# A change to a kernel

A Trainium2 kernel in raw Bass. Each change is traced through the code before it is run; then its result is given, and at the end why.

## The inputs

From the reference program:

~~~python
kernel_name = 'mk_xattn_ffn_d1_seqx_r2_9add9e'
~~~

The reference program's inputs, by name, type and shape:

~~~text
x: float32 [8, 512, 1024]
ctx_2048: float32 [8, 512, 1024]
L0_xattn_time_decay: float32 [1024]
L0_xattn_time_first: float32 [1024]
L0_ffn_Wg: float32 [1024, 4]
L0_ffn_bg: float32 [4]
L0_ffn_W1: float32 [4, 1024, 4096]
L0_ffn_W2: float32 [4, 4096, 1024]
~~~

## The kernel

This version passes the check below. Parts that the changes do not touch are left out, as marked.

~~~python
from contextlib import ExitStack
import concourse.bass as bass
from concourse import mybir
P = 128
F32 = mybir.dt.float32
F32R = mybir.dt.float32r
BF16 = mybir.dt.bfloat16
U32 = mybir.dt.uint32
ALU = mybir.AluOpType
ACT = mybir.ActivationFunctionType
AX_X = mybir.AxisListType.X
LN_EPS = 1e-5
EXP_LN_TABLE = 6
TOPK = 2
def at_least(engine, semaphore, value):
    if isinstance(value, int) and value <= 0:
        return
    engine.wait_ge(semaphore, value)
def token_mixing(nc, x, v, time_decay, time_first, w_gate, b_gate, out, z_dram, logits, ident):
    B, T, C = x.shape
    TT = T // P
    CC = C // P
    E = w_gate.shape[1]
    HALF = 512
    XB = 3
    NOW = 3
    RING = 4
    x_dram = x.rearrange("b (t p) c -> b p t c", p=P)
    v_dram = v.rearrange("b (t p) c -> b p t c", p=P)
    out_dram = out.rearrange("b (t p) c -> b p t c", p=P)
    z_out_dram = z_dram.rearrange("(b t p) c -> b p t c", p=P, t=TT)
    with ExitStack() as ctx:
        def sb(name, shape, dt=F32):
            return ctx.enter_context(nc.sbuf_tensor(name, shape, dt))
        def ps(name, shape, dt=F32):
            return ctx.enter_context(nc.psum_tensor(name, shape, dt))
        def sem(name):
            return ctx.enter_context(nc.semaphore(name))
        x_sb = sb("x_sb", [P, XB, TT, C])
        v_sb = sb("v_sb", [P, 2, TT, C])
        ek = sb("ek", [P, 2, TT, C])
        x1_sb = sb("x1_sb", [P, TT, C])
        now = sb("now", [P, NOW, 2, T])
        dn = sb("dn", [P, RING, 2, T])
        recip = sb("recip", [P, 2, T])
        y_sb = sb("y_sb", [P, CC, T])
        z_sb = sb("z_sb", [P, TT, C])
        z_t = sb("z_t", [P, 2, CC, P])
        wg_sb = sb("wg_sb", [P, CC, E])
        bg_sb = sb("bg_sb", [P, E])
        td_sb = sb("td_sb", [P, CC])
        tf_sb = sb("tf_sb", [P, CC])
        decay = sb("decay", [P, CC])
        scale_a = sb("scale_a", [P, CC])
        scale_b = sb("scale_b", [P, CC])
        eps = sb("eps", [P, 1])
        two = sb("two", [P, 1])
        bn = sb("bn", [P, 2, TT, 2, 6])
        mv = sb("mv", [P, 2, TT, 2])
        ln_tmp = sb("ln_tmp", [P, 2, 7, TT])
        rstd = sb("rstd", [P, 2, TT])
        shift = sb("shift", [P, 2, TT])
        ps_dn = ps("ps_dn", [P, 2, 2, T])
        ps_y = ps("ps_y", [P, 2, HALF])
        ps_z = ps("ps_z", [P, HALF])
        ps_lg = ps("ps_lg", [P, HALF])
        x_in = [[sem(f"x_in{buf}_{t}") for t in range(TT)] for buf in range(XB)]
        v_in = [[sem(f"v_in{par}_{t}") for t in range(TT)] for par in range(2)]
        x1_out = sem("x1_out")
        z_out = sem("z_out")
        par_in = sem("par_in")
        eps_set = sem("eps_set")
        clipped = sem("clipped")
        dec_exp = sem("dec_exp")
        params_ready = sem("params_ready")
        ident_zero = sem("ident_zero")
        ident_ready = sem("ident_ready")
        bn_done = [sem("bn_in_done"), sem("bn_out_done")]
        mv_ready = [sem("mv_in_ready"), sem("mv_out_ready")]
        log_done = [sem("log_in_done"), sem("log_out_done")]
        seed_ready = [sem("seed_in_ready"), sem("seed_out_ready")]
        refine = sem("refine")
        ln_ready = [sem("ln_in_ready"), sem("ln_out_ready")]
        ek_ready = sem("ek_ready")
        ekv_ready = sem("ekv_ready")
# ... lines 86 to 91 stand in the diff
        recip_ready = sem("recip_ready")
        quot_ready = sem("quot_ready")
        factor_ready = sem("factor_ready")
        y_ready = sem("y_ready")
        yt_ready = sem("yt_ready")
        x1_ready = sem("x1_ready")
        z_ready = sem("z_ready")
        zt_ready = sem("zt_ready")
        zt_copied = sem("zt_copied")
        lg_done = sem("lg_done")
        zt_copied_dve = sem("zt_copied_dve")
        logits_out = sem("logits_out")
        IN, OUT = 0, 1
        def z_buffer(b):
            return ek[:, (B - 1) % 2] if b == B - 1 else z_sb[:]
        def late_bank(b, i):
            return ps_dn[:, i // 2 % 2 if b == B - 1 else 0, i % 2]
        def on_dve(b, i):
            return i < 4 if b == B - 2 else i % 2 == 1
        late_at = {}
        late = [(b, i) for b in (B - 2, B - 1) for i in range(CC)]
        for key in late:
            late_at[key] = sum(1 for other in late[:late.index(key) + 1] if on_dve(*other) == on_dve(*key))
        def wait_late(engine, b, i):
            if on_dve(b, i):
                engine.wait_ge(zt_copied_dve, late_at[b, i])
            else:
                engine.wait_ge(zt_copied, CC * (B - 2) + late_at[b, i])
# ... lines 120 to 130 stand in the diff
                    sp.dma_start(x_sb[:, b % XB, t], x_dram[b, :, t]).then_inc(x_in[b % XB][t], 16)
            def load_v(b):
                at_least(sp, dn_t_ready, CC * (b - 1))
                for t in range(TT):
                    sp.dma_start(v_sb[:, b % 2, t], v_dram[b, :, t]).then_inc(v_in[b % 2][t], 16)
            def store_x1(b):
                sp.wait_ge(x1_ready, 2 * TT * (b + 1))
                sp.dma_start(out_dram[b], x1_sb[:]).then_inc(x1_out, 16)
            def store_z(b):
                sp.wait_ge(z_ready, TT * (b + 1))
# ... lines 141 to 146 stand in the diff
                    load_v(b + 1)
                if b + 2 < B:
                    load_x(b + 2)
                if b:
                    store_x1(b - 1)
                    store_z(b - 1)
            store_x1(B - 1)
            store_z(B - 1)
            sp.wait_ge(x1_out, 16 * B)
            sp.wait_ge(z_out, 16 * B)
        @block.gpsimd
        def _(pool):
            nc.gpsimd.memset(ident[:], 0.0).then_inc(ident_zero, 1)
            pool.wait_ge(ident_zero, 1)
            nc.gpsimd.affine_select(out=ident[:], in_=ident[:], compare_op=ALU.not_equal, fill=1.0, base=0,
                                    pattern=[[-1, P]], channel_multiplier=1).then_inc(ident_ready, 1)
            def weigh_values(b, t):
                pool.wait_ge(ek_ready, TT * b + t + 1)
                pool.wait_ge(v_in[b % 2][t], 16 * (b // 2 + 1))
                nc.gpsimd.tensor_tensor(v_sb[:, b % 2, t], ek[:, b % 2, t], v_sb[:, b % 2, t],
                                        ALU.mult).then_inc(ekv_ready, 1)
            def quotient(b, c):
                pool.wait_ge(recip_ready, CC * b + c + 1)
                nc.gpsimd.tensor_tensor(dn[:, c % RING], dn[:, c % RING],
                                        recip[:, c % 2].unsqueeze(1).to_broadcast([P, 2, T]),
                                        ALU.mult).then_inc(quot_ready, 1)
            def correct(b, c):
                at_least(pool, yt_ready, 2 * TT * (b - 1) + TT * (c // TT + 1))
                pool.wait_ge(factor_ready, CC * b + c + 1)
                nc.gpsimd.tensor_tensor(y_sb[:, c], dn[:, c % RING, 0], dn[:, c % RING, 1],
                                        ALU.mult).then_inc(y_ready, 1)
            made = [0]
            def refined(side, b):
                def step(instruction):
                    made[0] += 1
                    instruction.then_inc(refine, 1)
                    pool.wait_ge(refine, made[0])
                seed, var_e, neg_mean, square, fix, half = (ln_tmp[:, side, k] for k in range(1, 7))
                pool.wait_ge(mv_ready[side], b + 1)
                nc.gpsimd.tensor_scalar(var_e, mv[:, side, :, 1], LN_EPS, None, ALU.add)
                step(nc.gpsimd.tensor_scalar(neg_mean, mv[:, side, :, 0], -1.0, None, ALU.mult))
                pool.wait_ge(seed_ready[side], b + 1)
                step(nc.gpsimd.tensor_tensor(square, seed, seed, ALU.mult))
                step(nc.gpsimd.tensor_tensor(fix, square, var_e, ALU.mult))
                step(nc.gpsimd.tensor_scalar(half, fix, -0.5, 1.5, ALU.mult, ALU.add))
                at_least(pool, (ek_ready, z_ready)[side], TT * b)
# ... lines 193 to 200 stand in the diff
                    quotient(b, c)
                    if b == 0 and c == 1:
                        refined(IN, 1)
                    if b and c == 4:
                        refined(OUT, b - 1)
                    if b + 2 < B and c == 6:
                        refined(IN, b + 2)
                    if b + 1 < B and c in weigh_after:
                        weigh_values(b + 1, weigh_after[c])
                    correct(b, c)
            refined(OUT, B - 1)
        @block.scalar
        def _(act):
# ... lines 214 to 226 stand in the diff
                nc.scalar.activation(ln_tmp[:, side, 0], mv[:, side, :, 1], ACT.Ln,
                                     bias=eps[:, 0:1]).then_inc(log_done[side], 1)
                act.wait_ge(log_done[side], b + 1)
                nc.scalar.activation(ln_tmp[:, side, 1], ln_tmp[:, side, 0], ACT.Exp,
                                     scale=-0.5).then_inc(seed_ready[side], 1)
            def exp_k(b, t):
                if t == 0:
                    act.wait_ge(ln_ready[IN], b + 1)
                    at_least(act, dn_t_ready, CC * (b - 1))
                nc.scalar.activation(ek[:, b % 2, t], x_sb[:, b % XB, t], ACT.Exp, bias=shift[:, IN, t:t + 1],
                                     scale=rstd[:, IN, t:t + 1]).then_inc(ek_ready, 1)
            def reciprocal(b, c):
                n = CC * b + c
                act.wait_ge(dn_ready, n + 1)
                at_least(act, quot_ready, n - 1)
                nc.scalar.activation(recip[:, c % 2], dn[:, c % RING, 0], ACT.Ln).then_inc(ln_den, 1)
                act.wait_ge(ln_den, n + 1)
                nc.scalar.activation(recip[:, c % 2], recip[:, c % 2], ACT.Exp, scale=-1.0).then_inc(recip_ready, 1)
            def factor(b, c):
                n = CC * b + c
                act.wait_ge(quot_ready, n + 1)
                nc.scalar.activation(dn[:, c % RING, 0], dn[:, c % RING, 0], ACT.Identity, bias=two[:, 0:1],
                                     scale=-1.0).then_inc(factor_ready, 1)
            def copy_z_t(b, i):
                t, h = i // 2, i % 2
                act.wait_ge(zt_ready, CC * b + i + 1)
                at_least(act, lg_done, TT * b + t - 1)
                nc.scalar.copy(z_t[:, t % 2, 4 * h:4 * h + 4].rearrange("p c n -> p (c n)"),
                               ps_z[:]).then_inc(zt_copied, 1)
            def scaled_now(b, c):
# ... lines 257 to 262 stand in the diff
                if t == 0:
                    act.wait_ge(ln_ready[OUT], b + 1)
                    if b != B - 1:
                        at_least(act, z_out, 16 * b)
                if b != B - 1:
                    at_least(act, zt_ready, CC * (b - 1) + 2 * t + 2)
                nc.scalar.activation(z_buffer(b)[:, t], x1_sb[:, t], ACT.Identity, bias=shift[:, OUT, t:t + 1],
                                     scale=rstd[:, OUT, t:t + 1]).then_inc(z_ready, 1)
            def batch(b):
                for c in range(CC):
                    before = (b, c - 1) if c else (b - 1, CC - 1)
                    after = (b, c + 1) if c + 1 < CC else (b + 1, 0)
                    if before[0] >= 0:
                        reciprocal(*before)
                    if c == 5 and b:
                        seed(OUT, b - 1)
                    if c == 7 and b + 2 < B:
                        seed(IN, b + 2)
                    if b == 0 and c == 2:
                        seed(IN, 1)
                    if after[0] < B:
                        scaled_now(*after)
                    if b == 0:
                        if 2 <= c <= 5:
                            exp_k(1, c - 2)
                    elif c < TT and b + 1 < B:
                        exp_k(b + 1, c)
                    if c in (6, 7) and b:
                        normalise(b - 1, 2 * (c - 6))
                    if before[0] >= 0:
                        factor(*before)
                    if c in (6, 7) and b:
                        normalise(b - 1, 2 * (c - 6) + 1)
                    if c == 7 and b and b != B - 1:
                        copy_z_t(b - 1, 0)
                    if c <= 6 and b >= 2:
                        copy_z_t(b - 2, c + 1)
# ... lines 300 to 305 stand in the diff
            def copy_late(b, i):
                act.wait_ge(zt_ready, CC * b + i + 1)
                at_least(act, lg_done, TT * b + i // 2 - 1)
                nc.scalar.copy(z_t[:, i // 2 % 2, 4 * (i % 2):4 * (i % 2) + 4].rearrange("p c n -> p (c n)"),
                               late_bank(b, i)).then_inc(zt_copied, 1)
            reciprocal(B - 1, CC - 1)
            factor(B - 1, CC - 1)
            copy_late(B - 2, 4)
            copy_late(B - 2, 5)
            seed(OUT, B - 1)
            copy_late(B - 2, 6)
            copy_late(B - 2, 7)
            normalise(B - 1, 0)
            normalise(B - 1, 1)
            copy_late(B - 1, 0)
            normalise(B - 1, 2)
            copy_late(B - 1, 2)
            normalise(B - 1, 3)
            copy_late(B - 1, 4)
            copy_late(B - 1, 6)
        @block.vector
# ... lines 327 to 335 stand in the diff
                for t in range(TT):
                    if h == 0:
                        dve.wait_ge(x_in[b % XB][t], 16 * (b // XB + 1))
                    stats_of(IN, x_sb[:, b % XB], t, h)
            def aggregate(side, b):
                dve.wait_ge(bn_done[side], 2 * TT * (b + 1))
                for t in range(TT):
                    last = nc.vector.bn_aggr(mv[:, side, t], bn[:, side, t].rearrange("p h s -> p (h s)"))
                last.then_inc(mv_ready[side], 1)
            def scan(b, c):
                n = CC * b + c
                dve.wait_ge(now_ready, n + 1)
                for k in range(2):
                    part = ps_dn[:, c % 2, k]
                    nc.vector.tensor_tensor_scan(part, decay[:, c:c + 1].to_broadcast([P, T]), part,
                                                 0.0, ALU.mult, ALU.add).then_inc(scan_done, 1)
            def combine(b, c):
# ... lines 353 to 359 stand in the diff
            def residual(b, h, t):
                i = TT * h + t
                cols = slice(h * HALF, (h + 1) * HALF)
                if i == 0:
                    at_least(dve, x1_out, 16 * b)
                if h == 0:
                    at_least(dve, z_ready, TT * (b - 1) + t + 1)
                dve.wait_ge(yt_ready, 2 * TT * b + i + 1)
                nc.vector.tensor_tensor(x1_sb[:, t, cols], x_sb[:, b % XB, t, cols], ps_y[:, i % 2],
                                        ALU.add).then_inc(x1_ready, 1)
            def output_stats(b, h):
                for t in range(TT):
                    dve.wait_ge(x1_ready, 2 * TT * b + TT * h + t + 1)
                    stats_of(OUT, x1_sb, t, h)
            def chunk(b, c):
                scan(b, c)
                combine(b, c)
            def batch(b):
                chunk(b, 0)
                if b:
                    residual(b - 1, 0, 2)
                    residual(b - 1, 0, 3)
                else:
                    input_stats(1, 0)
                chunk(b, 1)
                if b:
                    output_stats(b - 1, 0)
                else:
                    input_stats(1, 1)
                    aggregate(IN, 1)
                chunk(b, 2)
                if b:
                    residual(b - 1, 1, 0)
                    residual(b - 1, 1, 1)
                chunk(b, 3)
                if b:
                    residual(b - 1, 1, 2)
                    residual(b - 1, 1, 3)
                chunk(b, 4)
                if b:
                    output_stats(b - 1, 1)
                    aggregate(OUT, b - 1)
                chunk(b, 5)
                if b + 2 < B:
                    input_stats(b + 2, 0)
                chunk(b, 6)
                if b + 2 < B:
                    input_stats(b + 2, 1)
                    aggregate(IN, b + 2)
# ... lines 409 to 418 stand in the diff
            dve.wait_ge(params_ready, 1)
            for b in range(B):
                batch(b)
            def copy_late(b, i):
                dve.wait_ge(zt_ready, CC * b + i + 1)
                at_least(dve, lg_done, TT * b + i // 2 - 1)
                nc.vector.tensor_copy(z_t[:, i // 2 % 2, 4 * (i % 2):4 * (i % 2) + 4].rearrange("p c n -> p (c n)"),
                                      late_bank(b, i)).then_inc(zt_copied_dve, 1)
            residual(B - 1, 0, 2)
            copy_late(B - 2, 0)
            residual(B - 1, 0, 3)
            copy_late(B - 2, 1)
            output_stats(B - 1, 0)
            copy_late(B - 2, 2)
            copy_late(B - 2, 3)
            for t in range(TT):
                residual(B - 1, 1, t)
            output_stats(B - 1, 1)
            aggregate(OUT, B - 1)
            for i in range(1, CC, 2):
                copy_late(B - 1, i)
            dve.wait_ge(lg_done, TT * B)
            nc.vector.tensor_tensor(logits[:], ps_lg[:, 0:TT * B * E].rearrange("p (n e) -> p e n", e=E),
                                    bg_sb[:].unsqueeze(2).to_broadcast([P, E, TT * B]), ALU.add).then_inc(logits_out, 1)
            dve.wait_ge(logits_out, 1)
        @block.tensor
        def _(pe):
            pe.wait_ge(ident_ready, 1)
            pe.wait_ge(par_in, 64)
            def transpose_z(b, i):
                t, h = i // 2, i % 2
                pe.wait_ge(z_ready, TT * b + t + 1)
                at_least(pe, zt_copied, CC * b + i)
                for c in range(4):
                    last = nc.tensor.transpose(ps_z[:, c * P:(c + 1) * P],
                                               z_buffer(b)[:, t, (4 * h + c) * P:(4 * h + c + 1) * P], ident[:])
                last.then_inc(zt_ready, 1)
            def route(b, t):
                col = E * (TT * b + t)
                for h in range(2):
                    pe.wait_ge(zt_copied, CC * b + 2 * t + h + 1)
                    for c in range(4 * h, 4 * h + 4):
                        last = nc.tensor.matmul(ps_lg[:, col:col + E], z_t[:, t % 2, c], wg_sb[:, c],
                                                start=(c == 0), stop=(c == CC - 1))
                last.then_inc(lg_done, 1)
            def transpose_chunk(b, c):
                n = CC * b + c
                at_least(pe, dn_ready, n - 1)
                if c == 0:
# ... lines 468 to 476 stand in the diff
                last.then_inc(dn_t_ready, 1)
            def transpose_y(b, h, t):
                i = TT * h + t
                pe.wait_ge(y_ready, CC * b + CC // 2 * (h + 1))
                at_least(pe, x1_ready, 2 * TT * b + i - 1)
                for c in range(4):
                    last = nc.tensor.transpose(ps_y[:, i % 2, c * P:(c + 1) * P],
                                               y_sb[:, 4 * h + c, t * P:(t + 1) * P], ident[:])
                last.then_inc(yt_ready, 1)
            def batch(b):
                for c in range(CC):
                    if c + 1 < CC:
                        transpose_chunk(b, c + 1)
                    elif b + 1 < B:
                        transpose_chunk(b + 1, 0)
                    if c % 2 == 1 and b >= 2:
                        route(b - 2, c // 2)
                    if c == 7 and b and b != B - 1:
                        transpose_z(b - 1, 0)
                    if c <= 6 and b >= 2:
                        transpose_z(b - 2, c + 1)
                    if c in (1, 2) and b:
                        transpose_y(b - 1, 1, 2 * (c - 1))
                        transpose_y(b - 1, 1, 2 * (c - 1) + 1)
                    if c in (6, 7):
                        transpose_y(b, 0, 2 * (c - 6))
                        transpose_y(b, 0, 2 * (c - 6) + 1)
            transpose_chunk(0, 0)
            for b in range(B):
                batch(b)
            def transpose_late(b, i):
                pe.wait_ge(z_ready, TT * b + i // 2 + 1)
                if i == 0:
                    pe.wait_ge(dn_ready, CC * B if b == B - 1 else CC * B - 1)
                if b == B - 2 and i >= 2:
                    wait_late(pe, b, i - 2)
                elif b == B - 1 and i < 2:
                    wait_late(pe, B - 2, 6 + i)
                elif b == B - 1 and i >= 4:
                    wait_late(pe, b, i - 4)
                for c in range(4):
                    k = 4 * (i % 2) + c
                    last = nc.tensor.transpose(late_bank(b, i)[:, c * P:(c + 1) * P],
                                               z_buffer(b)[:, i // 2, k * P:(k + 1) * P], ident[:])
                last.then_inc(zt_ready, 1)
            def route_late(b, t):
                col = E * (TT * b + t)
                for c in range(CC):
                    if c % 4 == 0:
                        wait_late(pe, b, 2 * t + c // 4)
                    last = nc.tensor.matmul(ps_lg[:, col:col + E], z_t[:, t % 2, c], wg_sb[:, c],
                                            start=(c == 0), stop=(c == CC - 1))
                last.then_inc(lg_done, 1)
            for i in range(4):
                transpose_late(B - 2, i)
            route_late(B - 2, 0)
            for t in range(TT):
                transpose_y(B - 1, 1, t)
            transpose_late(B - 2, 4)
            transpose_late(B - 2, 5)
            route_late(B - 2, 1)
            transpose_late(B - 2, 6)
            transpose_late(B - 2, 7)
            route_late(B - 2, 2)
            route_late(B - 2, 3)
            transpose_late(B - 1, 0)
            transpose_late(B - 1, 1)
            for t in range(TT):
                if t + 1 < TT:
                    transpose_late(B - 1, 2 * t + 2)
                    transpose_late(B - 1, 2 * t + 3)
                route_late(B - 1, t)
def feed_forward(nc, w1, w2, z_dram, out_rows, logits, ident, h_dram, xt_dram):
    E, D, H = w1.shape
    N = z_dram.shape[0]
    NT = N // P
    CAP = N // E
    ST = CAP // P
    HALF = 512
    HT = ST // 2
# ... lines 557 to 580 left out
    with ExitStack() as ctx:
        def sb(name, shape, dt=F32, stack=ctx):
            return stack.enter_context(nc.sbuf_tensor(name, shape, dt))
        def sem(name):
            return ctx.enter_context(nc.semaphore(name))
# ... lines 586 to 657 left out
        before = sb("before", [P, P], BF16, start)
# ... lines 659 to 712 left out
        x_in = [sem(f"x_in{s}") for s in range(3)]
# ... lines 714 to 789 left out
        def _(sp):
# ... lines 791 to 803 left out
            def load_x(e, k, t):
                n = block_at(e, k, t)
                at_least(sp, x_t_done, n - 2)
                m = n - BLOCKS
                sp.dma_start(x_ring[:, m % 3], xt_dram[t, X_ORDER[k]]).then_inc(x_in[m % 3], 16)
# ... lines 809 to 910 left out
        def _(pool):
# ... lines 912 to 953 left out
            def gather(e, t):
                at_least(pool, staged, 32 * turn_of(e, t))
# ... lines 956 to 972 left out
            def h_sums(e, p):
                n = pair_of(e, p)
                h12, h22, h11, h21 = (hp[:, k] for k in range(4))
                at_least(pool, sums_out, 16 * n)
                if p == 0:
                    at_least(pool, scattered[2], 16 * HT * e)
# ... lines 979 to 1020 left out
            for e in range(E):
                for p in range(PAIRS):
                    if e + 1 < E and p >= 7 and p % 2 == 1:
                        t = (p - 7) // 2
                        if t < HT:
                            if t == 0:
                                for c in (0, 3):
                                    at_least(pool, scattered[c], 16 * HT * e)
# ... lines 1029 to 1036 left out
                for c in range(4):
                    at_least(pool, scattered[c], 16 * HT * e)
# ... lines 1039 to 1047 left out
        def _(act):
            def split_w(n, k):
                wait_w_source(act, n, k)
                nc.scalar.copy(w_ops[k][0][:], w_source(n, k)).then_inc(w_hi_done, 1)
            def split_x(e, k, t):
# ... lines 1053 to 1056 left out
                nc.scalar.copy(x_ops[k][0][:, :, t * P:(t + 1) * P],
                               x_bank(e, k, t)[:].rearrange("p (c n) -> p c n", n=P)).then_inc(x_hi_done, 1)
            def split_h(e, ml):
                act.wait_ge(h_in[ml % 4], 16 * (HALVES // 4 * e + ml // 4 + 1))
                nc.scalar.copy(h_slot[ml % 4][0][:], h_slot[ml % 4][1][:].bitcast(F32)).then_inc(h_hi_done, 1)
            def split_v(e, ml):
                g, i, q = half_of(ml)
                wait_v_source(act, e, g, i, q)
                nc.scalar.copy(v_slot[ml % 3][0][:], v_source(g, i)[:, 2 * q:2 * q + 2]).then_inc(v_hi_done, 1)
            def keep(n, j):
                k = (0, 1, 2)[j]
                at_least(act, combined, 3 * n)
                act.wait_ge(p1_mm, STEPS * n + k + 1)
                nc.scalar.copy(kept[:, j], bank[4 * (n % 2) + (0, 1, 0)[j]][:]).then_inc(kept_done, 1)
# ... lines 1071 to 1150 left out
            def evacuate(e, g, i, t):
# ... lines 1152 to 1166 left out
                nc.scalar.activation(quadrant[c][:, t], bank[(i % 2) * 4 + t][:], ACT.Copy,
                                     scale=weight[:, e, s:s + 1]).then_inc(y_act, 1)
# ... lines 1169 to 1202 left out
            nc.scalar.activation(expd[:], t0[:], ACT.Exp).then_inc(expd_ready, 1)
# ... lines 1204 to 1211 left out
        def _(dve):
# ... lines 1213 to 1219 left out
            for e in range(E - 1):
                last = tt(beats[:, e, e:], logits[:, e:e + 1].to_broadcast([P, E - 1 - e, NT]), logits[:, e + 1:],
# ... lines 1222 to 1225 left out
            then(tt(t0[:], logits[:], best[:].unsqueeze(1).to_broadcast([P, E, NT]), ALU.subtract))
# ... lines 1227 to 1244 left out
            then(tt(score[:], t1[:], best[:].unsqueeze(1).to_broadcast([P, E, NT]), ALU.mult))
# ... lines 1246 to 1252 left out
            with dve.Fori(0, ROUNDS) as i:
                done = base + SEARCH * i
                dve.wait_ge(step, done)
                tt(cand[:], cut[:].unsqueeze(2).to_broadcast([P, E, DIGIT]),
                   digits[:].unsqueeze(1).to_broadcast([P, E, DIGIT]), ALU.bitwise_or).then_inc(step, 1)
                dve.wait_ge(step, done + 1)
                tt(over[:], score[:].unsqueeze(2).to_broadcast([P, E, DIGIT - 1, NT]),
                   cand_f[:, :, 1:].unsqueeze(3).to_broadcast([P, E, DIGIT - 1, NT]), ALU.is_ge).then_inc(step, 1)
                dve.wait_ge(step, done + 2)
                with nc.allow_low_precision(reason="counts up to 32 are exact in bfloat16"):
# ... lines 1263 to 1273 left out
            cut_b = cut_f.unsqueeze(2).to_broadcast([P, E, NT])
# ... lines 1275 to 1281 left out
            for m, t in ((0, t0), (1, t1)):
                for e in range(E):
                    last = nc.vector.tensor_tensor_scan(t[:, e], ones[:, 0:1].to_broadcast([P, NT]),
# ... lines 1285 to 1291 left out
            need_b = need[:].unsqueeze(2).to_broadcast([P, E, NT])
# ... lines 1293 to 1303 left out
            def hot_operands(e, part, parts):
                j = slice(part * NT // parts, (part + 1) * NT // parts)
                n = NT // parts
                return (j, iota_f[:].unsqueeze(1).to_broadcast([P, n, P]),
                        slot_f[:, 0, e, j].unsqueeze(2).to_broadcast([P, n, P]))
# ... lines 1309 to 1311 left out
            def payloads(e, slot_hot, payload):
                then(tt(slot_hot[:], iota_f[:, 0:ST].unsqueeze(1).to_broadcast([P, NT, ST]),
                        slot_f[:, 1, e].unsqueeze(2).to_broadcast([P, NT, ST]), ALU.is_equal))
                tt(payload[:, :, 0], slot_hot[:], iota_f[:, 0:NT].unsqueeze(2).to_broadcast([P, NT, ST]), ALU.mult)
                tt(payload[:, :, 1], slot_hot[:], part_u[:].unsqueeze(2).to_broadcast([P, NT, ST]), ALU.mult)
                for k in range(3):
                    last = tt(payload[:, :, 2 + k], slot_hot[:],
                              limbs[:, k, e].unsqueeze(2).to_broadcast([P, NT, ST]), ALU.mult)
# ... lines 1320 to 1344 left out
            def w_sums(n):
# ... lines 1346 to 1349 left out
                at_least(dve, w_hi_done, STEPS * n)
                at_least(dve, w_lo_done, STEPS * n)
# ... lines 1352 to 1376 left out
            def combine(e, p, j):
                n = pair_of(e, p)
                k, b, part = ((3, 1, 2), (4, 0, 1), (5, 2, 0))[j]
                at_least(dve, pure_out, 16 * n)
                at_least(dve, h_sum_done, 4 * n)
                if p == 0:
                    at_least(dve, scattered[1], 16 * HT * e)
# ... lines 1384 to 1386 left out
            def pair(e, p):
# ... lines 1388 to 1394 left out
                def hot_part(part):
                    if making:
                        at_least(dve, slots_ready, ell)
# ... lines 1398 to 1521 left out
        def _(pe):
# ... lines 1523 to 1539 left out
            def transpose_x(e, k, t):
                n = block_at(e, k, t)
                if e:
                    m = n - BLOCKS
                    block = x_ring[:, m % 3]
                    pe.wait_ge(x_in[m % 3], 16 * (m // 3 + 1))
# ... lines 1546 to 1551 left out
                if e == 0:
                    at_least(pe, x_lo_done, n - 3)
# ... lines 1554 to 1663 left out
def build(nc, x, ctx_2048, L0_xattn_time_decay, L0_xattn_time_first, L0_ffn_Wg, L0_ffn_bg, L0_ffn_W1, L0_ffn_W2, out):
    B, T, C = x.shape
    E = L0_ffn_Wg.shape[1]
# ... lines 1667 to 1691 left out
~~~

## The check

Each version is built for the chip and then run in the instruction-level simulator with its race detector on. The run must end, and the outputs must be finite and agree with the reference within bounds. A version can fail by a data race, a semaphore race, a deadlock, NaN or inf, wrong values, a read of memory that it has not written, or a refusal by the build. The simulator fills memory that was never written with NaN and refuses most reads of bytes that still belong to an earlier tile.

## Change 1, to the kernel above

~~~diff
--- before.py
+++ after.py
@@ -86,6 +86,7 @@
         first_ekv = sem("first_ekv")
         dn_t_ready = sem("dn_t_ready")
         now_ready = sem("now_ready")
+        head_ready = sem("head_ready")
         scan_done = sem("scan_done")
         dn_ready = sem("dn_ready")
         ln_den = sem("ln_den")
@@ -120,11 +121,6 @@
         block = ctx.enter_context(nc.Block())
         @block.sync
         def _(sp):
-            with nc.allow_non_contiguous_dma(reason="per-channel parameters, a few KB"):
-                sp.dma_start(td_sb[:], time_decay.rearrange("(c p) -> p c", p=P)).then_inc(par_in, 16)
-                sp.dma_start(tf_sb[:], time_first.rearrange("(c p) -> p c", p=P)).then_inc(par_in, 16)
-            sp.dma_start(wg_sb[:], w_gate.rearrange("(c p) e -> p c e", p=P)).then_inc(par_in, 16)
-            sp.dma_start(bg_sb[:], b_gate.unsqueeze(0).to_broadcast([P, E])).then_inc(par_in, 16)
             def load_x(b):
                 for t in range(TT):
                     at_least(sp, x1_ready, 2 * TT * (b - XB) + TT + t + 1)
@@ -141,6 +137,11 @@
                 sp.dma_start(z_out_dram[b], z_buffer(b)).then_inc(z_out, 16)
             load_x(0)
             load_v(0)
+            with nc.allow_non_contiguous_dma(reason="per-channel parameters, a few KB"):
+                sp.dma_start(td_sb[:], time_decay.rearrange("(c p) -> p c", p=P)).then_inc(par_in, 16)
+                sp.dma_start(tf_sb[:], time_first.rearrange("(c p) -> p c", p=P)).then_inc(par_in, 16)
+            sp.dma_start(wg_sb[:], w_gate.rearrange("(c p) e -> p c e", p=P)).then_inc(par_in, 16)
+            sp.dma_start(bg_sb[:], b_gate.unsqueeze(0).to_broadcast([P, E])).then_inc(par_in, 16)
             load_x(1)
             for b in range(B):
                 if b + 1 < B:
@@ -193,8 +194,6 @@
                 step(nc.gpsimd.tensor_tensor(rstd[:, side], half, seed, ALU.mult))
                 nc.gpsimd.tensor_tensor(shift[:, side], neg_mean, rstd[:, side], ALU.mult).then_inc(ln_ready[side], 1)
             refined(IN, 0)
-            for t in range(TT // 2):
-                weigh_values(0, t)
             for b in range(B):
                 weigh_after = {2: 0, 3: 1, 4: 2, 5: 3} if b == 0 else {0: 0, 2: 1, 3: 2, 5: 3}
                 for c in range(CC):
@@ -214,13 +213,6 @@
             nc.scalar.add_instruction(mybir.InstLoadActFuncSet(
                 act_func_set_id=EXP_LN_TABLE, name=nc.get_next_instruction_name(),
                 engine=mybir.EngineType.Activation))
-            act.wait_ge(par_in, 64)
-            nc.scalar.activation(decay[:], td_sb[:], ACT.Exp).then_inc(dec_exp, 1)
-            act.wait_ge(clipped, 2)
-            nc.scalar.activation(scale_a[:], scale_a[:], ACT.Exp, scale=-1.0)
-            nc.scalar.activation(scale_b[:], scale_b[:], ACT.Exp)
-            act.wait_ge(dec_exp, 1)
-            nc.scalar.activation(decay[:], decay[:], ACT.Exp, scale=-1.0).then_inc(params_ready, 1)
             act.wait_ge(eps_set, 2)
             def seed(side, b):
                 act.wait_ge(mv_ready[side], b + 1)
@@ -257,6 +249,8 @@
                 n = CC * b + c
                 act.wait_ge(dn_t_ready, n + 1)
                 at_least(act, dn_ready, n - NOW + 1)
+                at_least(act, y_ready, n - RING + 1)
+                nc.scalar.copy(dn[:, c % RING, :, 0:1], ps_dn[:, c % 2, :, 0:1]).then_inc(head_ready, 1)
                 nc.scalar.activation(now[:, n % NOW], ps_dn[:, c % 2], ACT.Copy,
                                      scale=scale_b[:, c:c + 1]).then_inc(now_ready, 1)
             def normalise(b, t):
@@ -300,6 +294,14 @@
             seed(IN, 0)
             for t in range(TT):
                 exp_k(0, t)
+            act.wait_ge(par_in, 64)
+            nc.scalar.activation(decay[:], td_sb[:], ACT.Exp).then_inc(dec_exp, 1)
+            act.wait_ge(clipped, 2)
+            nc.scalar.activation(scale_a[:], scale_a[:], ACT.Exp, scale=-1.0)
+            nc.scalar.activation(scale_b[:], scale_b[:], ACT.Exp)
+            act.wait_ge(dec_exp, 1)
+            nc.scalar.activation(decay[:], decay[:], ACT.Exp, scale=-1.0).then_inc(params_ready, 1)
+            act.wait_ge(params_ready, 1)
             scaled_now(0, 0)
             for b in range(B):
                 batch(b)
@@ -327,9 +329,6 @@
         def _(dve):
             nc.vector.memset(eps[:], LN_EPS).then_inc(eps_set, 1)
             nc.vector.memset(two[:], 2.0).then_inc(eps_set, 1)
-            dve.wait_ge(par_in, 64)
-            nc.vector.tensor_scalar(scale_a[:], tf_sb[:], 0.0, None, ALU.max).then_inc(clipped, 1)
-            nc.vector.tensor_scalar(scale_b[:], tf_sb[:], 0.0, None, ALU.min).then_inc(clipped, 1)
             def stats_of(side, src, t, h):
                 nc.vector.bn_stats(bn[:, side, t, h], src[:, t, h * HALF:(h + 1) * HALF]).then_inc(bn_done[side], 1)
             def input_stats(b, h):
@@ -353,7 +352,7 @@
                 n = CC * b + c
                 dve.wait_ge(scan_done, 2 * n + 2)
                 at_least(dve, y_ready, n - RING + 1)
-                nc.vector.tensor_copy(dn[:, c % RING, :, 0:1], ps_dn[:, c % 2, :, 0:1])
+                dve.wait_ge(head_ready, n + 1)
                 nc.vector.scalar_tensor_tensor(dn[:, c % RING, :, 1:T], ps_dn[:, c % 2, :, 0:T - 1],
                                                scale_a[:, c:c + 1], now[:, n % NOW, :, 1:T], ALU.mult,
                                                ALU.add).then_inc(dn_ready, 1)
@@ -409,10 +408,15 @@
                 chunk(b, 7)
                 residual(b, 0, 0)
                 residual(b, 0, 1)
-            input_stats(0, 0)
-            input_stats(0, 1)
+            for t in range(TT):
+                dve.wait_ge(x_in[0][t], 16)
+                stats_of(IN, x_sb[:, 0], t, 0)
+                stats_of(IN, x_sb[:, 0], t, 1)
             aggregate(IN, 0)
-            for t in range(TT // 2, TT):
+            dve.wait_ge(par_in, 64)
+            nc.vector.tensor_scalar(scale_a[:], tf_sb[:], 0.0, None, ALU.max).then_inc(clipped, 1)
+            nc.vector.tensor_scalar(scale_b[:], tf_sb[:], 0.0, None, ALU.min).then_inc(clipped, 1)
+            for t in range(TT):
                 dve.wait_ge(ek_ready, t + 1)
                 dve.wait_ge(v_in[0][t], 16)
                 nc.vector.tensor_tensor(v_sb[:, 0, t], ek[:, 0, t], v_sb[:, 0, t], ALU.mult).then_inc(first_ekv, 1)
@@ -468,9 +472,9 @@
                     pe.wait_ge(ek_ready, TT * (b + 1))
                 for k, src in enumerate((ek, v_sb)):
                     if k == 1 and c == 0:
-                        pe.wait_ge(ekv_ready, TT * b + TT // 2)
+                        at_least(pe, ekv_ready, TT * b)
                         if b == 0:
-                            pe.wait_ge(first_ekv, TT // 2)
+                            pe.wait_ge(first_ekv, TT)
                     for t in range(TT):
                         last = nc.tensor.transpose(ps_dn[:, c % 2, k, t * P:(t + 1) * P],
                                                    src[:, b % 2, t, c * P:(c + 1) * P], ident[:])
~~~

### Trace

1. The hunks, in order.
 - Adds semaphore `head_ready`.
 - SP: the four `par_in` DMAs move from the queue head to after `load_x(0)` and `load_v(0)`.
 - Pool: drops `weigh_values(0, t)` for t = 0, 1.
 - ACT: the block for `decay`, `scale_a`, `scale_b` moves after `exp_k(0, t)` and gains `act.wait_ge(params_ready, 1)`.
 - ACT `scaled_now`: new wait on `y_ready`, and a copy `ps_dn[:, c % 2, :, 0:1]` into `dn[:, c % RING, :, 0:1]`, incrementing `head_ready`.
 - DVE: the clips of `tf_sb` move after `aggregate(IN, 0)`.
 - DVE `combine`: its head copy is replaced by `dve.wait_ge(head_ready, n + 1)`.
 - DVE: first stats go per t; the first weighing covers all four t.
 - PE: thresholds become `ekv_ready` at `TT * b` and `first_ekv` at `TT`.

2. SP order. Do the parameter loads sit behind a wait? `load_x(0)` waits for `2*4*(0-3)+4+t+1`, which is at most -16, so `at_least` skips it. `load_v(0)` waits for -8, also skipped. The four loads raise `par_in` to 64, and every waiter asks for the full 64, so partial DMA increments cannot satisfy one early. PE, ACT and DVE still wait 64.

3. Start-up cycle. DVE sets eps and two (`eps_set` 2), makes eight stats with `x_in[0][t]` at 16, then aggregates at `bn_done` 8. ACT passes `eps_set`, seeds at `mv_ready` 1; Pool runs `refined(IN, 0)`; ACT runs `exp_k(0, 0..3)`. DVE meanwhile clips, giving `clipped` 2, before it waits for `ek_ready`. ACT then finds `par_in` 64 and `clipped` 2, and raises `params_ready`. No party waits on one behind it.

4. Are the parameters ready at their readers? `scale_b` is written in place by ACT and read by `scaled_now(0, 0)` on ACT. The last decay exp carries `params_ready`, and the Trainium skill's PSUM page calls the ScalarE queue strict FIFO, with attached updates firing on completion. ACT waits for that increment, so the pipeline hazard on `scale_b` is closed too. DVE waits `params_ready` 1 before `scan` uses `decay` and `combine` uses `scale_a`. `dec_exp` still separates the two decay exps.

5. Weighing counts. Batch 0: DVE makes four products, `first_ekv` 4, each after `ek_ready` t+1 and `v_in[0][t]` 16. PE asks for `ekv_ready` 0 (skipped) and `first_ekv` 4. Batch 1: Pool's `weigh_values(1, 0..3)` makes `ekv_ready` 4, and PE asks 4*1 = 4. For b = B-1 Pool has made 4*(B-1), which is the value asked. Nothing underwaits or waits for ever.

6. Do later writers of `ek[:, 0]` and `v_sb[:, 0]` wait for DVE's reads? `exp_k(2, 0)` and `load_v(2)` wait `dn_t_ready` 8; the first PE v transpose already needed `first_ekv` 4. Closed. `aggregate(IN, 1)` rewrites `mv` after DVE waited on `ek_ready`, which follows `ln_ready` and hence Pool's and ACT's reads of the first statistics.

7. Head value. Formerly element 0 was read after the scan. The scan starts from 0.0, so its element 0 is `decay*0 + part[0]` = `part[0]`. The copy before the scan takes the same fp32 number, unscaled as before. The value is kept.

8. Can the scan overwrite element 0 while ACT copies it? `scan` waits only `now_ready` n+1, carried by the next ACT instruction, not by the copy. ACT runs in FIFO order, so the later activation's completion increment follows the copy. The unsignalled `scale_a` and `scale_b` exps ahead of `params_ready` have the same structure. The scan is ordered after the read.

9. PSUM banks, assuming T = 512 as `ps_z` and the four 128-wide transposes suggest: each `(c % 2, k)` is one bank. The copy reads two banks of parity c % 2 after `dn_t_ready` n+1. PE had waited `dn_ready` n-1 before writing chunk n, so DVE has left chunk n-2 in those banks. At n = 5, DVE may work on chunk 4, in the other parity's banks. PE next writes that parity for chunk 7 after `dn_ready` 6, which follows `head_ready` 6. No collision.

10. The `dn` slot. At n = 4 slot 0 is rewritten: ACT waits `y_ready` 4-4+1 = 1, so `correct(0, 0)` has read it, and that followed factor 0 and quotient 0. At n = 8 it waits 5, covering chunk 4. DVE writes columns 1:T, ACT column 0: disjoint bytes. `reciprocal(n)` reads column 0 after `dn_ready` n+1, whose producer waited `head_ready` n+1; thus even ACT's own write is signalled before it is reread. Pool reads after `recip_ready`, later in the same chain.

11. Does the new `y_ready` wait close a cycle? ACT iteration j runs `reciprocal(j-1)`, `scaled_now(j+1)`, `factor(j-1)`. The wait asks j-2, namely chunks up to j-3. `factor(j-3)` was issued in iteration j-2. For j = 3, `scaled_now(4)` needs `correct(0, 0)` and factor 0, issued at j = 1.

12. Pool work ahead of `correct` is the harder part. `refined(IN, 1)` precedes `correct(0, 1)` and needs `seed(IN, 1)` at ACT c = 2, where `scaled_now(0, 3)` waits 0. `weigh_values(1, 0)` precedes `correct(0, 2)` and needs `exp_k(1, 0)` of ACT c = 2; chunk 2 is first asked for at c = 5. In later batches `refined(OUT, b-1)` precedes `correct(b, 4)` and needs the seed at ACT c = 5; chunk 4 is first asked for at c = 7. `refined(IN, b+2)` precedes `correct(b, 6)`, needs the seed at c = 7, and chunk 6 is asked for in the next batch at c = 1.

13. `yt_ready` behind `correct`. `correct(b, 0)` needs 8(b-1)+4, from PE's c = 7 of batch b-1, whose t = 3 needs `x1_ready` 8(b-1)+2, made before DVE enters `chunk(b, 0)`. `correct(b, 4)` needs 8b: the last transpose needs `x1_ready` 8(b-1)+6, from `residual(b-1, 1, 1)` after `chunk(b, 2)`. The new `y_ready` wait on ACT first asks for chunk 4 at `scaled_now(b+1, 0)`, issued at ACT c = 7. Residuals of h = 0 need `z_ready` from `normalise(b-2, ...)`, which stands ahead in ACT order and needs only `refined(OUT, b-2)`. No cycle.

14. Tail. `transpose_late` reuses parity 0 after `dn_ready` CC*B-1 and parity 1 after CC*B, each implying the head copy completed. The copy is PSUM to SBUF on ScalarE in fp32, legal. One more semaphore among a few dozen in this phase is small.

15. Weighing. No fault followed from any hunk. The riskiest access is the ACT head copy of `ps_dn` and `dn`; it is closed by `act.wait_ge(dn_t_ready, n + 1)`, `at_least(act, y_ready, n - RING + 1)`, the FIFO-ordered `now_ready`, and `dve.wait_ge(head_ready, n + 1)`. The forecast is that the version passes.

Verdict before the run: it passes the check (chance of passing: 93 in 100).

### Result

The version passed the check. It also gave the right result on a Trainium2 chip.

## Why change 1 passed

A near version failed with a data race:

~~~text
RaceCondition: Single-core race (core 0)
READ(scale_b) without proper synchronization with prior op WRITE(scale_b) which is Activation instruction #9, but this READ is only synchronized with Activation instructions through #7.
Prior Instruction I-838 : ACT Activation out=[dt.float32@scale_b_set:[[8, 128], [1, 8]]] in=[dt.float32@scale_b_set:[[8, 128], [1, 8]], 0, 1, 0] func=ActivationFunctionType.Exp 
Current Instruction I-843 : ACT Activation out=[dt.float32@now_set:[[3072, 128], [1, 1024]]] in=[dt.float32@ps_dn_set:[[2048, 128], [1, 1024]], 0, dt.float32@scale_b_set:[[8, 128], [1, 1]], 0] func=ActivationFunctionType.Copy  update:S[now_ready]++1
~~~

From that version to this one:

~~~diff
--- before.py
+++ after.py
@@ -302,4 +302,5 @@
             act.wait_ge(dec_exp, 1)
             nc.scalar.activation(decay[:], decay[:], ACT.Exp, scale=-1.0).then_inc(params_ready, 1)
+            act.wait_ge(params_ready, 1)
             scaled_now(0, 0)
             for b in range(B):
~~~

The riskiest place is the relocated parameter block. It now ends directly before `scaled_now(0, 0)`, whose Copy reads `scale_b[:, c:c + 1]` as its scale on the engine that just wrote it. `act.wait_ge(params_ready, 1)` keeps it right: the last decay Exp follows the `scale_b` Exp in ScalarE's FIFO, so waiting for its increment covers the earlier write.

The near version lacks only that line. Its message names WRITE(scale_b) by I-838 as Activation #9, and I-843, the Copy into `now`, as synchronized only through #7. If the table load counts as #0, #7 is likely the first decay Exp, awaited through `dec_exp`; that count is inferred. DVE's own `params_ready` wait orders nothing for this first ACT read.

Before the change the block stood first, and `act.wait_ge(log_done[side], b + 1)` in `seed(IN, 0)` waited on a later ACT instruction, which covered the `scale_b` write. Moving the block removed that cover.

The rule comes from the message and the Trainium skill's VectorE page: issue order does not make a same-engine read-after-write safe. That page reports a ScalarE accumulator output read stale as the next `scale` operand. The near version on a chip: not run.

The trace in hindsight. The forecast was right. Step 4 decided it: it noted that `scale_b` is written and read on ACT and closed the pair with the awaited `params_ready`. It did not name the old cover, the `log_done` wait.

Step 9 has an ambiguous phrase: "PE next writes that parity for chunk 7" follows "the other parity's banks", those of chunk 4. That parity is next written for chunk 6, after `dn_ready` 5. Chunk 7 after `dn_ready` 6 belongs to chunk 5's parity, and read so the phrase is true. The conclusion stands.

Step 13 says that `normalise(b-2, ...)` needs only `refined(OUT, b-2)`. That is false: for a batch other than the last, `normalise` also has waits on `z_out` (at t = 0) and on `zt_ready`, which the step does not trace. The change touches neither wait, and the run ended without a deadlock.

Step 9 assumes T = 512, and the counts use TT = 4 and CC = 8. The code does not print them, but the near version's message bears them out: a row of `ps_dn` is 2048 elements, which is 2 * 2 * T, and a row of `scale_b` is 8, which is CC. Step 12 traces no `weigh_values` of later batches; the run settles that no deadlock arises there, and the check and chip run show the moved head copy giving right values.

To carry over. When a block that computes ScalarE scale operands is moved next to its first reader, check which wait on a later-issued or same ACT instruction covered the writes before, and whether one still stands between. A wait on an earlier instruction of the block, such as `dec_exp` here, does not cover the later writes.
